# A change to a kernel

A Trainium2 kernel in raw Bass. Each change is traced through the code before it is run; then its result is given, and at the end why.

## The inputs

From the reference program:

~~~python
kernel_name = 'mk_flamingo_gated_d2_seqx_r4_0a4cf0'
~~~

The reference program's inputs, by name, type and shape:

~~~text
x: float32 [2, 1024, 256]
ctx_1024: float32 [2, 77, 256]
mask_BxS2_bf0: bool [2, 77]
g_xattn: float32 [2]
g_ffn: float32 [2]
L0_xattn_Wq: float32 [256, 256]
L0_xattn_bq: float32 [256]
L0_xattn_Wk: float32 [256, 256]
L0_xattn_bk: float32 [256]
L0_xattn_Wv: float32 [256, 256]
L0_xattn_bv: float32 [256]
L0_ffn_w_gate: float32 [768, 256]
L0_ffn_w_up: float32 [768, 256]
L0_ffn_w_down: float32 [256, 768]
L1_xattn_Wq: float32 [256, 256]
L1_xattn_bq: float32 [256]
L1_xattn_Wk: float32 [256, 256]
L1_xattn_bk: float32 [256]
L1_xattn_Wv: float32 [256, 256]
L1_xattn_bv: float32 [256]
L1_xattn_Wo: float32 [256, 256]
L1_xattn_bo: float32 [256]
L1_xattn_logit_scale: float32 [16]
L1_xattn_bias_table: float32 [257, 16]
L1_ffn_w_red: float32 [256, 16]
L1_ffn_wg: float32 [8, 16]
L1_ffn_W1: float32 [8, 256, 512]
L1_ffn_b1: float32 [8, 512]
L1_ffn_W2: float32 [8, 512, 256]
L1_ffn_b2: float32 [8, 256]
~~~

## The kernel

This version passes the check below. Parts that the changes do not touch are left out, as marked.

~~~python
import numpy as np
import concourse.bass as bass
from concourse import mybir
from contextlib import ExitStack
F32 = mybir.dt.float32
BF16 = mybir.dt.bfloat16
I16 = mybir.dt.int16
I32 = mybir.dt.int32
U8 = mybir.dt.uint8
ALU = mybir.AluOpType
ACT = mybir.ActivationFunctionType
AX = mybir.AxisListType
ds = bass.ds
P = 128
NB, S, D = 2, 1024, 256
NT = NB * S // P
TB = S // P
KEYS = 77
CH = D // P
# ... lines 20 to 22 left out
HQK = HQ * KEYS
# ... lines 24 to 36 left out
NEAR = 2
EXT = NEAR * P + KEYS - 1
ROW = D + 2
NMR, RSTD = D, D + 1
KINDS = 5
WHERE = 2
EPS = 1e-5
MAGIC = 1.5 * 2.0 ** 23
U16 = 2.0 ** 16
QMAX = 32767.0
TINY = 1e-12
NEG = -(2.0 ** 126)
NOWHERE = 1 << 20
GATHERS = (1, 1, 2, 4, 4, 4, 4, 3)
AHEAD = 12
MX, MG, MZ, MU, MP = 1, 2, 3, 4, 5
CSC, K1, V1S, WRT_, WGT_, GMS = 1, 2, 3, 4, 5, 6
class Signals:
    def __init__(self, sem):
# ... lines 56 to 63 stand in the diff
        self.ld_ext = sem("ld_ext")
        self.ld_near = sem("ld_near")
        self.keepv_sb = sem("keepv_sb")
        self.ld_w = sem("ld_w")
        self.ld_b = sem("ld_b")
        self.ext_stored = sem("ext_stored")
        self.consts = sem("consts")
        self.pool_consts = sem("pool_consts")
        self.ctxT_ps = sem("ctxT_ps")
        self.ctxT_sb = sem("ctxT_sb")
        self.wq0T_ps = sem("wq0T_ps")
        self.wq0T_sb = sem("wq0T_sb")
        self.k0_ps = sem("k0_ps")
        self.k0_sb = sem("k0_sb")
        self.a0_ps = sem("a0_ps")
        self.a0_sb = sem("a0_sb")
        self.v0_ps = sem("v0_ps")
        self.v0_sb = sem("v0_sb")
        self.els_sb = sem("els_sb")
# ... lines 83 to 94 left out
        self.tg_sb = sem("tg_sb")
# ... lines 96 to 111 left out
        self.xT_ps = sem("xT_ps")
        self.xT_sb = sem("xT_sb")
# ... lines 114 to 197 left out
        self.dve_step = sem("dve_step")
# ... lines 199 to 202 left out
class Chain:
    def __init__(self, eng, sem):
        self.eng, self.sem, self.base, self.n = eng, sem, 0, 0
# ... lines 206 to 211 left out
    def enter(self, i, per):
        self.done, self.per = self.base + self.n, per
        self.base, self.n = self.done + i * per, 0
    def leave(self, times):
        assert self.n == self.per, (self.n, self.per)
        self.base, self.n = self.done + times * self.per, 0
def flamingo_kernel(nc, a, out):
    ctx = ExitStack()
    with ctx:
        def sb(name, shape, dt=F32):
            return ctx.enter_context(nc.sbuf_tensor(name, shape, dt))
        def sem(name):
            return ctx.enter_context(nc.semaphore(name))
        bank = [ctx.enter_context(nc.psum_tensor(f"bank{i}", [P, 512], F32)) for i in range(8)]
        pb = [b[:, :] for b in bank]
        rows_d = nc.dram_tensor("token_rows", [NT * P, ROW], F32).ap()
        ext_d = nc.dram_tensor("bias_by_distance", [H, EXT], F32).ap()
        X = sb("x_rows", [P, NT, ROW])
        YT = sb("yT", [P, CH, NB * S])
        BIGG = sb("big_g", [P, FJ * NB * S])
        BIGU = sb("big_u", [P, FJ * NB * S])
# ... lines 233 to 247 left out
        ident = sb("ident", [P, P])
        flipb = sb("flipb", [P, P], BF16)
        ones = sb("ones", [P, P])
        onesb = sb("onesb", [P, P], BF16)
        before = sb("before", [P, P], BF16)
# ... lines 253 to 256 left out
        warm = sb("warm", [1, 1])
# ... lines 258 to 263 left out
        earlier = sb("earlier", [P, E, E])
# ... lines 265 to 269 left out
        gates = sb("gates", [P, 4])
        tg = sb("tg", [P, 4])
# ... lines 272 to 274 left out
        WV0 = part(BIGU, 1024, [P, CH, D])
        bq0 = sb("bq0", [P, CH])
        bk0 = sb("bk0", [P, CH])
        bv0 = part(BIGU, 8704, [1, D])
        CTXT = part(BIGU, 8960, [P, CH, NB * KEYS])
        WQ0T = part(BIGU, 1536, [P, CH, D])
        K0T = part(BIGU, 2048, [P, CH, NB * KEYS])
        A0 = sb("a0", [P, CH, NB * KEYS])
        V0 = sb("v0", [KEYS, NB, D])
        s0 = part(BIGU, 3072, [P, 4, KEYS])
        R0 = part(BIGU, 3392, [P, NB * KEYS])
# ... lines 286 to 407 left out
        hT = part(YW, 2048, [P, 2, HID])
        res = part(YW, 3072, [P, 2, D])
        ob = part(YW, 3584, [P, 2, D])
        NPB = TB // 2
        FAR = NPB - NEAR // 2
        def position(t):
            return t // TB * TB + (t - NEAR) % TB
        def tile_at(p):
            return p // TB * TB + (p + NEAR) % TB
        s = Signals(sem)
        block = ctx.enter_context(nc.Block())
        @block.sync
        def _(sp):
            def chunks(w):
                return w.rearrange("(c p) n -> p c n", p=P)
            def column(v):
                return v.rearrange("(c p) -> p c", p=P)
            def row(v):
                return v.rearrange("(a n) -> a n", a=1)
# ... lines 427 to 443 stand in the diff
            sp.dma_start(WN[:, 96:144, :].rearrange("p (j q) k -> p j (q k)", j=CH),
                         a["L0_ffn_w_down"].rearrange("(j p) c -> p j c", p=P)).then_inc(s.ld_ffn, 16)
            sp.dma_start(WQ1[:, :, :], chunks(a["L1_xattn_Wq"])).then_inc(s.ld_l1, 16)
            sp.dma_start(WO1[:, :, :], chunks(a["L1_xattn_Wo"])).then_inc(s.ld_l1, 16)
            sp.dma_start(bq1[:, :], column(a["L1_xattn_bq"]), allow_slow_non_contiguous=True).then_inc(s.ld_l1, 16)
            sp.dma_start(bk1[:, :], column(a["L1_xattn_bk"]), allow_slow_non_contiguous=True).then_inc(s.ld_l1, 16)
            sp.dma_start(bo1[:, :], row(a["L1_xattn_bo"]).to_broadcast([P, D])).then_inc(s.ld_l1, 16)
            sp.dma_start(ls[:, :], a["L1_xattn_logit_scale"].rearrange("(h a) -> h a", a=1)).then_inc(s.ld_l1, 16)
            mask = a["mask_BxS2_bf0"].rearrange("b k -> (b k)").rearrange("(a n) -> a n", a=1)
            sp.dma_start(keep8[:, :], mask.to_broadcast([P, NB * KEYS])).then_inc(s.ld_l1, 16)
            sp.dma_start(wg[:, :], a["L1_ffn_wg"]).then_inc(s.ld_l1, 16)
            sp.dma_start(keepc8[:, :], a["mask_BxS2_bf0"].rearrange("b k -> k b"),
                         allow_slow_non_contiguous=True).then_inc(s.ld_l1, 16)
            sp.dma_start(tabT, a["L1_xattn_bias_table"].rearrange("r h -> h r"), allow_slow_non_contiguous=True).then_inc(s.ld_ext, 16)
            sp.wait_ge(s.ext_sb, 1)
            sp.dma_start(ext_d, ext).then_inc(s.ext_stored, 16)
            sp.wait_ge(s.gu_ps, 2 * FJ * NQB)
            sp.dma_start(CTXL, a["ctx_1024"].rearrange("b k d -> k b d")).then_inc(s.ld_late, 16)
            sp.dma_start(WK1, chunks(a["L1_xattn_Wk"])).then_inc(s.ld_late, 16)
# ... lines 463 to 481 left out
            sp.dma_start(rows_t[:, 0:TB, :], X[:, 0:TB, :]).then_inc(s.row_stored, 16)
            sp.dma_start(rows_t[:, TB + NEAR:NT, :], X[:, TB + NEAR:NT, :]).then_inc(s.row_stored, 16)
            sp.wait_ge(s.ln_row, 2)
            sp.dma_start(rows_t[:, TB:TB + NEAR, :], X[:, TB:TB + NEAR, :]).then_inc(s.row_stored, 16)
        @block.gpsimd
        def _(pool):
            c = Chain(pool, s.pool_step)
            c.link(pool.memset(ident[:, :], 0.0))
            c.link(pool.memset(ones[:, :], 1.0))
            c.link(pool.affine_select(out=ident[:, :], in_=ident[:, :], compare_op=ALU.not_equal, fill=1.0,
                                      base=0, pattern=[[-1, P]], channel_multiplier=1))
            pool.tensor_copy(onesb[:, :], ones[:, :])
# ... lines 494 to 497 left out
            pool.memset(warm[:, :], 0.0)
            pool.memset(GM[:, :, :], 0.0)
            pool.memset(mhalf[:, :], -0.5).then_inc(s.consts, 1)
            c.link(pool.affine_select(out=headof[:, :], in_=ones[:, 0:8], compare_op=ALU.is_ge, fill=0.0,
# ... lines 502 to 511 left out
            c.link(pool.affine_select(out=earlier[:, :, :], in_=ones[:, 0:E * E].rearrange("p (a b) -> p a b", a=E),
# ... lines 513 to 524 left out
            pool.tensor_copy(tile_no[:, :, 0:TB - NEAR], turn_b[:, :, NEAR:TB])
            pool.tensor_copy(tile_no[:, :, TB - NEAR:TB], turn_b[:, :, 0:NEAR])
            pool.tensor_copy(vals[:, :, 1], self_i)
            pool.tensor_copy(rank[:, :], rank_i).then_inc(s.pool_consts, 1)
            def rstds(t, mv_ready, done, per):
                pool.wait_ge(mv_ready, t + 4)
                pool.sem_inc(s.pool_past, 1)
                c.link(pool.tensor_scalar(ve[:, :], mv[:, :, 1], EPS, None, ALU.add))
                pool.tensor_tensor(rstd[:, :], ve[:, :], mhalf[:, 0:4], ALU.pow).then_inc(done, 1)
            def rstds_of(a, b, ready, done, n):
                pool.wait_ge(ready, n)
                c.link(pool.tensor_scalar(ve4[:, a:b], mv4[:, a:b, 1], EPS, None, ALU.add))
                pool.tensor_tensor(rstd4[:, a:b], ve4[:, a:b], mhalf[:, a:b], ALU.pow).then_inc(done, 1)
            def quantised(n, part_):
                b = slice(48 * n, 48 * (n + 1))
                if part_ == 0:
                    pool.wait_ge(s.wstep_sb, n + 1)
                    if n:
                        pool.wait_ge(s.wq_sb, n)
                    pool.tensor_tensor(WNI, WN[:, b, :], wrec[:, b].unsqueeze(2).to_broadcast([P, 48, BLK]),
                                       ALU.mult).then_inc(s.wsteps_sb, 1)
                else:
                    pool.wait_ge(s.wround_sb, n + 1)
                    (pool.tensor_tensor(WN[:, b, :], WNI, wscale[:, b].unsqueeze(2).to_broadcast([P, 48, BLK]),
                                              ALU.mult)).then_inc(s.wq_sb, 1)
            def rstds_a(g):
# ... lines 551 to 557 stand in the diff
                if g == 0:
                    pool.wait_ge(s.y_b, 4)
                    quantised(0, 1)
            pool.wait_ge(s.ld_l1, 16 * 9)
            def all_max(n):
                pool.wait_ge(s.am_sb, n)
                k = 2 * (n - 1)
                pool.partition_all_reduce(sc[:, k + 1:k + 2], sc[:, k:k + 1], P,
                                          bass.bass_isa.ReduceOp.max).then_inc(s.ar_sb, 1)
            quantised(1, 0)
            pool.tensor_scalar(mneg[:, :].rearrange("p (b k) -> p b k", b=NB),
                               keep8[:, :].rearrange("p (b k) -> p b k", b=NB)[:, :, ::-1], NEG, None,
                               ALU.mult).then_inc(s.const_sb, 1)
            pool.wait_ge(s.ld_ext, 16)
            c.link(pool.tensor_copy(ext[:, EXT - MAXD + 1:EXT], tabT[:, 0:1].to_broadcast([H, MAXD - 1])))
            pool.tensor_copy(ext[:, 0:EXT - MAXD + 1], tabT[:, 0:EXT - MAXD + 1][:, ::-1]).then_inc(s.ext_sb, 1)
            pool.wait_ge(s.wss_sb, 1)
            pool.tensor_tensor(wss[:, 1:2], wss[:, 0:1], half[:, :], ALU.pow).then_inc(s.wnorm_sb, 1)
            quantised(1, 1)
# ... lines 577 to 584 left out
            for b in range(NB):
                for ci in range(CH):
                    n = (b * CH + ci) * 8
                    last = pool.tensor_tensor(KBD[:, n:n + 8, :],
# ... lines 589 to 597 left out
            pool.tensor_tensor(X[:, :, 0:D], X[:, :, 0:D], bo1[:, :].unsqueeze(1).to_broadcast([P, NT, D]),
# ... lines 599 to 607 left out
            rstds_of(0, TB, s.mv_d, s.rstd_d, TB)
            rstds_of(TB + NEAR, NT, s.mv_d, s.rstd_d, NT - NEAR)
            rstds_of(TB, TB + NEAR, s.mv_d, s.rstd_d, NT)
# ... lines 611 to 623 left out
                pool.wait_ge(s.res_sb, 2 + t + 1)
                pool.indirect_dma_start(out.rearrange("b s d -> (b s) d"),
                                        bass.IndirectOffsetOnAxis(sid[:, t:t + 1], 0),
                                        res[:, t % 2, :], None, bounds_check=NB * S - 1,
                                        oob_is_err=False).then_inc(s.rows_out0 if t % 2 == 0 else s.rows_out1, 16)
            pool.wait_ge(s.row_stored, 16 * 3)
            pool.wait_ge(s.owner_sb, 1)
            for t in range(AHEAD):
                gather(t)
            for t in range(NS):
                rows_out(t)
                if t + AHEAD < NS:
                    gather(t + AHEAD)
            pool.wait_ge(s.rows_out0, 16 * (NS // 2 + 1))
            pool.wait_ge(s.rows_out1, 16 * (NS // 2))
        @block.scalar
        def _(act):
            c = Chain(act, s.act_step)
            def copy(out_, in_, ready, n, done, **k):
# ... lines 643 to 660 stand in the diff
                    act.activation(pa[:, u, :], s0[:, u, :], ACT.Exp, bias=nmax[:, u:u + 1],
                                   accum_out=den[:, g % 2, u:u + 1]).then_inc(s.p0, 1)
            def weights0T(g):
                copy(pTa.rearrange("k u p -> k (u p)"), pb[3][0:KEYS, :], s.pT0_ps, g + 1, s.pT0_sb)
            def y2T_out(g):
                for ci in range(CH):
                    copy(YT[:, ci, g * QB:(g + 1) * QB], pb[6 + ci], s.y2T_ps, CH * g + ci + 1, s.y2T_sb)
            def rounded(n):
# ... lines 669 to 680 stand in the diff
                    rounded(0)
                if g < NT // 4 - 1:
# ... lines 683 to 688 stand in the diff
            y2T_out(2)
            act.wait_ge(s.ld_l1, 16 * 9)
            act.activation(els[:, :], ls[:, :], ACT.Exp).then_inc(s.els_sb, 1)
            for g in range(3):
                copy(FW[:, (3 + g) * 512:(4 + g) * 512], pb[g], s.wT_ps, g + 1, s.wT_sb)
            y2T_out(NT // 4 - 1)
            act.sem_inc(s.gu_sb, FJ)
            for q in range(NQB):
                copy(YT[:, :, q * QB:(q + 1) * QB], YT[:, :, q * QB:(q + 1) * QB], s.tq_y, q + 1, s.nq, bias=-MAGIC)
            act.wait_ge(s.pool_consts, 1)
            def gate_out(q, j):
                copy(GT[:, j, q * QB:(q + 1) * QB], pb[j], s.gu_ps, FJ * q + j + 1, s.gu_sb)
            for q in range(NQB):
                if q == 1:
                    rounded(1)
                if q == 2:
                    rounded(2)
                if q == 3:
                    act.activation(warm[:, :], warm[:, :], ACT.Sigmoid)
                for j in range(FJ):
                    gate_out(q, j)
            for g in range(3):
                copy(FW[:, g * 512:(g + 1) * 512], pb[(6, 7, 0)[g]], s.wT_ps, 3 + g + 1, s.wT_sb)
            act.wait_ge(s.ext_stored, 16)
            act.wait_ge(s.scal_g, 1)
            def up_out(q, first=False):
                for h in range(2):
                    act.wait_ge(s.z_done, 2 * q + h + 1)
                    n3 = ng[:, h, :].rearrange("p (j n) -> p j n", j=3)
                    c.link(act.activation(n3, GT[:, 3 * h:3 * h + 3, ds(q * QB, QB)], ACT.Copy,
                                          scale=sc[:, 13:14]))
                    sigmoid = act.activation(sig[:, h, :], ng[:, h, :], ACT.Sigmoid, scale=sc[:, 12:13])
                    if h:
                        c.link(sigmoid)
                        act.activation(sigi, sig[:, 1, :], ACT.Copy, scale=U16).then_inc(s.sig_done, 1)
                    else:
                        sigmoid.then_inc(s.sig_done, 1)
                    for j in range(3 * h, 3 * h + 3):
                        if j < 2 and first:
                            act.wait_ge(s.um_ps, j + 1)
                        copy(UT_[:, j, ds(q * QB, QB)], pb[j], s.gu_ps, FJ * (NQB + q) + j + 1, s.gu_sb)
# ... lines 730 to 736 left out
            for g in range(3):
                copy(FW[:, (6 + g) * 512:(7 + g) * 512], pb[g], s.wT_ps, 6 + g + 1, s.wT_sb)
            copy(CTXLT, pb[3][:, 0:2 * NB * KEYS].rearrange("p (c n) -> p c n", c=CH), s.ctxL_ps, 1, s.ctxL_sb)
            act.wait_ge(s.scal_z, 1)
            with act.Fori(0, NQB) as q:
                for h in range(2):
                    act.wait_ge(s.p_done, 2 * q + h + 1)
                    act.activation(nz[:, h, :].rearrange("p (j n) -> p j n", j=3),
                                   GT[:, 3 * h:3 * h + 3, ds(q * QB, QB)], ACT.Copy,
                                   scale=sc[:, 22:23] if h else sc[:, 15:16])
                    act.wait_ge(s.scal_u, 1)
                    act.activation(nu[:, h, :].rearrange("p (j n) -> p j n", j=3),
                                   UT_[:, 3 * h:3 * h + 3, ds(q * QB, QB)], ACT.Copy,
                                   scale=sc[:, 17:18]).then_inc(s.nzu_done, 1)
            copy(WRT, pb[6][0:G, 0:D], s.l1_ps, WRT_, s.wrT_sb)
            copy(WGNT[:, :], pb[6][0:G, D:D + E], s.l1_ps, WGT_, s.wgT_sb)
            act.wait_ge(s.keepv_sb, 1)
            for b in range(NB):
                copy(V1[:, b * H:(b + 1) * H, 0:HD], pb[5][0:KEYS, b * D:(b + 1) * D].rearrange("p (n d) -> p n d", d=HD),
                     s.l1_ps, V1S, s.v1_sb, scale=keepv[:, b:b + 1])
            def ints(o, n, k):
                copy(UT_[:, :, ds(o, n)], GT[:, :, ds(o, n)], s.tq_p, k, s.no_done, bias=-MAGIC)
# ... lines 759 to 764 left out
            def y3_out(q):
                for u in range(4):
                    o = position(4 * q + u) * P
                    copy(YT[:, :, o:o + P], pb[4 + u][:, 0:D].rearrange("p (c n) -> p c n", c=CH),
                         s.y3T_ps, 4 + 4 * q + u + 1, s.y3T_sb)
            def y3_out_late(q):
                for k in range(2):
                    o = position(4 * q + 2 * k) * P
                    copy(YT[:, :, o:o + 2 * P].rearrange("p c (u n) -> p u c n", u=2),
# ... lines 774 to 779 left out
            copy(GM[:, :, 0:E], pb[7][:, 0:CH * E].rearrange("p (c e) -> p c e", c=CH), s.l1_ps, GMS, s.gm_sb)
# ... lines 781 to 783 left out
            def weightsT(t, hq, u):
                copy(pT[:, hq * HQ:(hq + 1) * HQ, u * P:(u + 1) * P], pb[6 + u][0:KEYS, :].rearrange("k (h p) -> k h p", h=HQ),
                     s.pT_ps, NQ * t + 2 * hq + u + 1, s.pT_sb)
            def heads_out(t, j):
                copy(oT[:, 2 * j:2 * j + 2, :], pb[j].rearrange("p (a n) -> p a n", a=2), s.oT_ps, t + j + 1, s.oT_sb)
# ... lines 789 to 791 left out
            def exponents(t, hq, u):
                e4 = e_[:, u, hq * HQK:(hq + 1) * HQK]
                act.wait_ge(s.e_sub, NQ * t + 2 * hq + u + 1)
                act.activation(e4, e4, ACT.Exp).then_inc(s.e_exp, 1)
# ... lines 796 to 817 left out
            for b in range(NB):
                pair(b * TB, first=b == 0)
                if b == 0:
                    y3_out_late(NQB - 1)
                with act.Fori(1, FAR) as i:
                    pair(b * TB + 2 * i)
                pair(b * TB + 2 * FAR, last=b == NB - 1)
# ... lines 825 to 827 left out
            def y4T_out(k):
                copy(y4T[:, 2 * k:2 * k + 2, :], pb[(2, 3, 6, 7)[k % 4]].rearrange("p (a d) -> p a d", a=2),
                     s.y4T_ps, 2 * k + 2, s.y4T_sb)
            def logits_out(g):
                copy(lT[:, g, :], pb[(0, 4)[g % 2]][:, 0:P], s.lT_ps, g + 1, s.lT_sb)
# ... lines 833 to 846 left out
            act.activation(EX, LX, ACT.Exp).then_inc(s.ex_sb, 1)
            firsts = [sum(GATHERS[:n]) for n in range(len(GATHERS))]
            def normalised(u, i):
# ... lines 850 to 853 left out
                act.activation(ys[:, u, :], row[:, 0:D], ACT.Identity, scale=row[:, RSTD:RSTD + 1],
                               bias=row[:, NMR:NMR + 1]).then_inc(s.ys_sb, 1)
            def transposed(u, i):
                copy(ysT[:, u, :], pb[u][:, 0:D], s.ysT_ps, 2 * i + u + 1, s.ysT_sb)
# ... lines 858 to 860 left out
            act.activation(warm[:, :], warm[:, :], ACT.Gelu)
# ... lines 862 to 875 left out
            for i in range(NP - 2):
                step(i, (0, 1), (0, 1), (0, 1))
            step(NP - 2, (0, 1), (0, 1), (0,))
            step(NP - 1, (0, 1), (0,), ())
            step(NP, (0,), (), ())
        @block.vector
        def _(dve):
            c = Chain(dve, s.dve_step)
            def stats(tiles, ready, after=None):
                if after is not None:
                    dve.wait_ge(*after)
                    dve.sem_inc(s.dve_past, 1)
                marks = [c.mark(dve.bn_stats(stat[:, u, :], x)) for u, x in enumerate(tiles)]
                dve.wait_ge(s.dve_step, marks[3])
                dve.sem_inc(s.dve_past, 1)
                for u in range(4):
                    dve.bn_aggr(mv[:, u, :], stat[:, u, :]).then_inc(ready, 1)
            def normalise(u, y, x):
                return dve.tensor_scalar(y, x, mv[:, u, 0:1], rstd[:, u:u + 1], ALU.subtract, ALU.mult)
# ... lines 895 to 902 stand in the diff
                    c.mark(dve.bn_stats(stat0[:, u, :], X[:, 4 * g + u, 0:D]))
                dve.wait_ge(s.dve_step, c.base + c.n)
                for u in range(4):
                    dve.bn_aggr(mv4[:, 4 * g + u, :], stat0[:, u, :]).then_inc(s.mv_a, 1)
            def scores0(g):
                b = 4 * g // TB
                dve.wait_ge(s.rstd_a, g + 1)
                if g:
                    dve.wait_ge(s.p0, 4 * g)
                dve.wait_ge(s.s0_ps, g + 1)
                for u in range(4):
                    c.mark(dve.scalar_tensor_tensor(s0[:, u, :], pb[2][:, u * KEYS:(u + 1) * KEYS],
                                                    rstd4[:, 4 * g + u:4 * g + u + 1], R0[:, b * KEYS:(b + 1) * KEYS],
                                                    ALU.mult, ALU.add))
                dve.wait_ge(s.dve_step, c.base + c.n)
                dve.tensor_reduce(nmax[:, :], s0, AX.X, ALU.max, negate=True).then_inc(s.nmax_a, 1)
            def weight_steps(n):
                b = slice(48 * n, 48 * (n + 1))
                c.link(dve.tensor_reduce(wamax[:, b], WN[:, b, :], AX.X, ALU.max, apply_absolute_value=True))
                c.link(dve.tensor_scalar(wscale[:, b], wamax[:, b], 1.0 / 7.0, TINY, ALU.mult, ALU.max))
                dve.reciprocal(wrec[:, b], wscale[:, b]).then_inc(s.wstep_sb, 1)
            def y2_made(g):
                dve.wait_ge(s.rstd_b, g + 1)
                if g:
                    dve.wait_ge(s.y2T_ps, CH * g)
                for u in range(4):
                    normalise(u, y2a[:, u, :], X[:, 4 * g + u, 0:D]).then_inc(s.y_b, 1)
            def y2_largest(g):
                dve.wait_ge(s.y_b, 4 * g + 4)
                c.mark(dve.tensor_reduce(amY[:, g:g + 1], y2a, AX.XY, ALU.max, apply_absolute_value=True))
            dve.wait_ge(s.wq0T_ps, 1)
            c.link(dve.tensor_reduce(wqm, pb[1].rearrange("p (c n) -> p c n", c=CH), AX.X, ALU.add))
            dve.tensor_scalar(wqm, wqm, -1.0 / D, None, ALU.mult).then_inc(s.wqm_sb, 1)
            dve.wait_ge(s.ld_k0, 16 * 3)
            dve.wait_ge(s.k0_ps, 1)
            for ci in range(CH):
# ... lines 939 to 949 stand in the diff
            def attended(g):
                dve.wait_ge(s.p0, 4 * g + 4)
                c.link(dve.reciprocal(rden[:, :], den[:, g % 2, :]))
                for u in range(4):
                    x = X[:, 4 * g + u, 0:D]
                    dve.wait_ge(s.o0_ps, 4 * g + (2 if u < 2 else 4))
                    dve.scalar_tensor_tensor(x, pb[(0 if g == 3 else 4) + u // 2][:, u % 2 * D:(u % 2 + 1) * D], rden[:, u:u + 1], x,
                                             ALU.mult, ALU.add).then_inc(s.x1_done, 1)
            def stats_b(g):
                stats([X[:, 4 * g + u, 0:D] for u in range(4)], s.mv_b, (s.x1_done, 4 * g + 4))
            for g in range(2):
                attended(g)
                stats_b(g)
                scores0(g + 2)
                y2_made(g)
                y2_largest(g)
            attended(2)
            stats_b(2)
            attended(3)
# ... lines 969 to 986 left out
            c.link(dve.tensor_reduce(sc[:, 0:1], amY[:, :], AX.X, ALU.max))
            dve.tensor_scalar(diag[:, :], ident[:, :], sc[:, 0:1], None, ALU.mult).then_inc(s.am_sb, 1)
            dve.wait_ge(s.ar_sb, MX)
            c.link(dve.tensor_reduce(sc[:, 1:2], pb[3][:, 0:P], AX.X, ALU.max))
# ... lines 991 to 1001 left out
            dve.tensor_reduce(wss[:, 0:1], wg2[:, :], AX.X, ALU.add).then_inc(s.wss_sb, 1)
            dve.memset(V1[:, :, HD + 1:VE], 0.0)
            c.link(dve.tensor_scalar(WO1[:, :, :], WO1[:, :, :], tg[:, 1:2], None, ALU.mult))
            dve.tensor_scalar(bo1[:, :], bo1[:, :], tg[:, 1:2], None, ALU.mult).then_inc(s.wo_sb, 1)
# ... lines 1006 to 1011 left out
            c.link(dve.tensor_reduce(nkeep[:, :], kept.rearrange("p (b k) -> p b k", b=NB), AX.X, ALU.add))
# ... lines 1013 to 1018 left out
            with dve.Fori(0, NQB) as q:
                c.enter(q, FJ)
                for j in range(FJ):
                    dve.wait_ge(s.gu_sb, FJ + FJ * q + j + 1)
                    c.mark(dve.tensor_reduce(amG[:, ds(FJ * q + j, 1)], GT[:, j, ds(q * QB, QB)], AX.X, ALU.max,
# ... lines 1024 to 1026 left out
            dve.tensor_reduce(sc[:, 2:3], amG[:, :], AX.X, ALU.max).then_inc(s.am_sb, 1)
# ... lines 1028 to 1051 left out
            def largest_up(q, h, done=0):
                for j in range(3 * h + done, 3 * h + 3):
                    dve.wait_ge(s.gu_sb, FJ + FJ * (NQB + q) + j + 1)
                    c.mark(dve.tensor_reduce(amU[:, ds(FJ * q + j, 1)], UT_[:, j, ds(q * QB, QB)], AX.X, ALU.max,
                                             apply_absolute_value=True))
            def gate_quarter(q, first=False):
                if first:
                    for j in range(2):
                        dve.wait_ge(s.gu_ps, FJ * NQB + j + 1)
                        dve.tensor_reduce(amU[:, j:j + 1], pb[j], AX.X, ALU.max,
# ... lines 1062 to 1080 left out
            dve.tensor_reduce(sc[:, 4:5], amZ[:, :], AX.X, ALU.max).then_inc(s.am_sb, 1)
            dve.tensor_reduce(sc[:, 6:7], amU[:, :], AX.X, ALU.max).then_inc(s.am_sb, 1)
# ... lines 1083 to 1103 left out
            dve.tensor_reduce(sc[:, 8:9], amP[:, :], AX.X, ALU.max).then_inc(s.am_sb, 1)
# ... lines 1105 to 1122 left out
            c.link(dve.tensor_reduce(kmean[:, :, :], K1T[:, :, :].rearrange("p c (b k) -> p c b k", b=NB), AX.X, ALU.add))
# ... lines 1124 to 1130 left out
            scalar(21, sc[:, 19:20], ALU.mult, tg[:, 2:3])
            def x2(t, ps):
                dve.wait_ge(s.dn_ps, t + 1)
                dve.scalar_tensor_tensor(rows(t), ps[:, 0:D], sc[:, 21:22], rows(t),
# ... lines 1135 to 1168 left out
            def quarter(t, k, near=None):
# ... lines 1170 to 1179 left out
                c.link(dve.tensor_reduce(m4, s4, AX.X, ALU.max))
# ... lines 1181 to 1210 left out
            for b in range(NB):
                if b:
                    pair(b * TB, (b - 1) * TB)
                else:
                    first_pair()
                with dve.Fori(1, FAR) as i:
                    c.enter(i - 1, per)
                    pair(b * TB + 2 * i, b * TB + NEAR + 2 * i - 2)
                c.leave(FAR - 1)
                dve.wait_ge(s.near_sb, 1)
                pair(b * TB + 2 * FAR, b * TB + TB - 2, b)
            def router_in(a, b):
                for p in range(a, b):
                    t = tile_at(p)
                    dve.wait_ge(s.rstd_d, 1 if p < TB else 2 if p < NT - NEAR else 3)
                    dve.tensor_scalar(y4[:, p, :], X[:, t, 0:D], mv4[:, t, 0:1], rstd4[:, t:t + 1],
                                      ALU.subtract, ALU.mult).then_inc(s.y_d, 1)
            def ln_rows(a, b):
                dve.tensor_copy(X[:, a:b, RSTD], rstd4[:, a:b])
                return dve.scalar_tensor_tensor(X[:, a:b, NMR], mv4[:, a:b, 0], -1.0, rstd4[:, a:b],
                                                ALU.mult, ALU.mult)
            router_in(0, TB)
            router_in(TB, TB + 2)
            head_out(NT - 2, 0)
            head_out(NT - 2, 1)
            router_in(TB + 2, NT - NEAR)
            residual(NT - 2, (NB - 1) * TB, 0)
            residual(NT - 2, (NB - 1) * TB, 1)
            moments(NT - 2, (NB - 1) * TB)
            ln_rows(0, TB)
            ln_rows(TB + NEAR, NT).then_inc(s.ln_row, 1)
            router_in(NT - NEAR, NT)
            ln_rows(TB, TB + NEAR).then_inc(s.ln_row, 1)
            dve.wait_ge(s.lg_ps, NT // 4)
            lg = pb[1].rearrange("p (t e) -> p t e", e=32)[:, :, 0:E]
            c.link(dve.tensor_reduce(LM[:, :], lg, AX.X, ALU.max))
# ... lines 1247 to 1251 left out
            c.link(dve.tensor_reduce(LM[:, :], OH, AX.X, ALU.max))
            dve.tensor_tensor(OHB[:, :, :], OH, LMB, ALU.is_equal).then_inc(s.oh_sb, 1)
            dve.wait_ge(s.ex_sb, 1)
            c.link(dve.tensor_reduce(coef[:, :], EX, AX.X, ALU.add))
            c.link(dve.reciprocal(coef[:, :], coef[:, :]))
            dve.tensor_scalar(coef[:, :], coef[:, :], tg[:, 3:4], None, ALU.mult).then_inc(s.coef_sb, 1)
            dve.wait_ge(s.cnt_ps, 1)
            c.link(dve.tensor_reduce(tot[:, :], pb[1][:, 0:NT * E].rearrange("p (t e) -> p e t", e=E), AX.X, ALU.add))
# ... lines 1260 to 1263 left out
            c.link(dve.tensor_reduce(start_e[:, :], earlier[:, :, :], AX.X, ALU.add))
# ... lines 1265 to 1267 left out
            c.link(dve.tensor_reduce(LM[:, :], CUM, AX.X, ALU.add))
# ... lines 1269 to 1289 left out
            c.link(dve.tensor_reduce(eslot[:, :], slot[:, :, :], AX.X, ALU.add))
# ... lines 1291 to 1339 left out
        def _(pe):
            def mm(out_, lhsT, rhs, first, last):
                return pe.matmul(out_, lhsT=lhsT, rhs=rhs, start=first, stop=last)
            pe.wait_ge(s.consts, 1)
            pe.wait_ge(s.ld_l0, 16 * 2)
            for ci in range(CH):
                for b in range(NB):
                    o = (ci * NB + b) * KEYS
                    ins = pe.transpose(pb[0][:, o:o + KEYS], CTX[:, b, ci * P:(ci + 1) * P], ident[0:KEYS, 0:KEYS])
            ins.then_inc(s.ctxT_ps, 1)
            for dj in range(CH):
                for ci in range(CH):
                    ins = pe.transpose(pb[1][:, dj * D + ci * P:dj * D + (ci + 1) * P],
                                       WQ0[:, ci, dj * P:(dj + 1) * P], ident[:, :])
            ins.then_inc(s.wq0T_ps, 1)
            def keysT(ps, w, ctx, done):
                for dj in range(CH):
                    for ci in range(CH):
                        ins = mm(ps[:, dj * NB * KEYS:(dj + 1) * NB * KEYS], w[:, ci, dj * P:(dj + 1) * P],
                                 ctx[:, ci, :], ci == 0, ci == CH - 1)
                ins.then_inc(done, 1)
            def values(ps, w, bias, ctx, done):
                for b in range(NB):
                    for ci in range(CH):
                        mm(ps[0:KEYS, b * D:(b + 1) * D], ctx[:, ci, b * KEYS:(b + 1) * KEYS], w[:, ci, :], ci == 0, False)
                    ins = mm(ps[0:KEYS, b * D:(b + 1) * D], ones[0:1, 0:KEYS], bias, False, True)
                ins.then_inc(done, 1)
# ... lines 1367 to 1373 stand in the diff
                    mm(pb[3][:, ci * NB * KEYS:(ci + 1) * NB * KEYS], WQ0T[:, dj, ci * P:(ci + 1) * P], K0T[:, dj, :],
                       dj == 0, dj == CH - 1)
            for dj in range(CH):
# ... lines 1377 to 1395 stand in the diff
                if g:
                    pe.wait_ge(s.nmax_a, g)
                for u in range(4):
                    for ci in range(CH):
                        ins = mm(pb[2][:, u * KEYS:(u + 1) * KEYS], xTa[:, ci, u * P:(u + 1) * P], A0[:, ci, sl],
                                 ci == 0, ci == CH - 1)
                ins.then_inc(s.s0_ps, 1)
            def weights0T(g):
                for u in range(4):
                    pe.wait_ge(s.p0, 4 * g + u + 1)
                    ins = pe.transpose(pb[3][0:KEYS, u * P:(u + 1) * P], pa[:, u, :], ident[:, :])
                ins.then_inc(s.pT0_ps, 1)
            def attended0(g):
                pe.wait_ge(s.pT0_sb, g + 1)
                if g in (1, 2):
                    pe.wait_ge(s.x1_done, 4 * g)
                if g == 3:
                    pe.wait_ge(s.xT_sb, CH * NT // 4)
                for u in range(4):
                    mm(pb[(0 if g == 3 else 4) + u // 2][:, u % 2 * D:(u % 2 + 1) * D], pTa[:, u, :], V0[:, 4 * g // TB, :],
                       True, True).then_inc(s.o0_ps, 1)
            def y2_in(g):
                pe.wait_ge(s.y_b, 4 * g + 4)
                if g:
                    pe.wait_ge(s.y2T_sb, CH * g)
                for ci in range(CH):
# ... lines 1422 to 1441 stand in the diff
            y2_in(1)
            attended0(3)
            y2_in(2)
            WF = TMP[:, 0:4608]
            src = [1536 + j * D + ci * P for ci in range(CH) for j in range(FJ)]
            src += [j * D + ci * P for ci in range(CH) for j in range(FJ)]
            src += [3072 + o * F + j * P for j in range(FJ) for o in range(CH)]
            def weightsT(w, ps):
                for k in range(4):
                    ins = pe.transpose(ps[:, k * P:(k + 1) * P], WF[:, src[4 * w + k]:src[4 * w + k] + P], ident[:, :])
                ins.then_inc(s.wT_ps, 1)
            pe.wait_ge(s.wq_sb, 1)
            pe.wait_ge(s.x1_done, NT)
            for g in range(3):
                weightsT(3 + g, pb[g])
            y2_in(NT // 4 - 1)
            pe.wait_ge(s.am_sb, MX)
            mm(pb[3][:, 0:P], ones[:, :], diag[:, :], True, True).then_inc(s.ar_sb, 1)
            pe.wait_ge(s.wT_sb, 3)
            pe.wait_ge(s.y2T_sb, CH * NQB)
            for n, w in enumerate((WGT, WUT)):
# ... lines 1463 to 1468 left out
                with pe.Fori(0, NQB) as q:
                    if n == 0:
                        pe.wait_ge(s.nq, q + 1)
                    for j in range(FJ):
                        pe.wait_ge(s.gu_sb, FJ * (n * NQB + q) + j + 1)
                        for ci in range(CH):
                            ins = mm(pb[j], w[:, ci, j * P:(j + 1) * P], YT[:, ci, ds(q * QB, QB)], ci == 0, ci == CH - 1)
                        ins.then_inc(s.gu_ps, 1)
            def layer1_operands():
# ... lines 1478 to 1481 left out
                for ci in range(CH):
                    for b in range(NB):
                        o = (ci * NB + b) * KEYS
                        ins = pe.transpose(pb[3][:, o:o + KEYS], CTXL[:, b, ci * P:(ci + 1) * P], ident[0:KEYS, 0:KEYS])
# ... lines 1486 to 1488 left out
                for ci in range(CH):
                    ins = mm(pb[4][:, ci:ci + 1], expand[:, ci * P:(ci + 1) * P], hscale[:, :], True, True)
# ... lines 1491 to 1493 left out
                values(pb[5], WV1, bv1, CTXLT, s.l1_ps)
                for ci in range(CH):
                    ins = pe.transpose(pb[6][0:G, ci * P:(ci + 1) * P], WR[:, ci, :], ident[:, :])
# ... lines 1497 to 1499 left out
                pe.transpose(pb[6][0:G, D:D + E], wgn[:, :], ident[0:E, 0:E]).then_inc(s.l1_ps, 1)
                pe.wait_ge(s.wgT_sb, 1)
                for ci in range(CH):
                    ins = mm(pb[7][:, ci * E:(ci + 1) * E], WRT[:, ci * P:(ci + 1) * P], WGNT[:, :], True, True)
# ... lines 1504 to 1506 left out
            def down_tile(t, ps):
                pe.wait_ge(s.no_done, t + 1 if t < 2 else t // 2 + 2)
                for j in range(FJ):
                    ins = mm(ps[:, 0:D], UT_[:, j, t * P:(t + 1) * P], WDT[:, j, :], j == 0, j == FJ - 1)
# ... lines 1511 to 1516 left out
            def queries(t):
                for dj in range(CH):
                    for ci in range(CH):
                        ins = mm(pb[4][:, dj * 2 * P:(dj + 1) * 2 * P], WQ1[:, ci, dj * P:(dj + 1) * P],
# ... lines 1521 to 1545 left out
            def scores(b, t, hq, near, first):
                cols = slice(hq * HQK, (hq + 1) * HQK)
                ci, n = hq // 2, (b * CH + hq // 2) * 8 + (hq % 2) * HQ
                for u in range(2):
                    ps = pb[2 + u][:, 0:HQK]
                    if hq or not first:
                        pe.wait_ge(s.e_sub, NQ * t + 2 * hq + u - 1)
                    ins = mm(ps, qT[:, ci, u * P:(u + 1) * P], KBD[:, n:n + HQ, :].rearrange("p h k -> p (h k)"), True, True)
                    ins.then_inc(s.s_ps, 1)
            def weightsT(t, hq):
                for u in range(2):
                    pe.wait_ge(s.e_exp, NQ * t + 2 * hq + u + 1)
                    for h in range(HQ):
                        ins = pe.transpose(pb[6 + u][0:KEYS, h * P:(h + 1) * P],
                                           e_[:, u, hq * HQK + h * KEYS:hq * HQK + (h + 1) * KEYS], ident[:, :])
                    ins.then_inc(s.pT_ps, 1)
            def heads(b, t, hq):
                pe.wait_ge(s.pT_sb, NQ * t + 2 * hq + 2)
                for g in range(HQ):
                    h = hq * HQ + g
                    ins = mm(pb[hq // 2][g * VE:(g + 1) * VE, hq % 2 * 2 * P:(hq % 2 + 1) * 2 * P], V1[:, b * H + h, :],
# ... lines 1567 to 1569 left out
            def tokens_back(t):
                pe.wait_ge(s.oT_sb, t + 2)
                for u in range(2):
                    for hq in range(NQ):
                        ins = pe.transpose(pb[(4, 1)[u]][:, hq * P:(hq + 1) * P], oT[:, hq, u * P:(u + 1) * P], ident[:, :])
                    ins.then_inc(s.o_ps, 1)
            def project_in(t):
                for u in range(2):
                    pe.wait_ge(s.att_sb, t + u + 1)
                    for ci in range(CH):
                        ins = pe.transpose(pb[5][:, (CH * u + ci) * P:(CH * u + ci + 1) * P],
                                           att[:, u, ci * P:(ci + 1) * P], ident[:, :])
                ins.then_inc(s.attT_ps, 2)
            def project(t):
                pe.wait_ge(s.attT_sb, t + 2)
                for u in range(2):
                    for ci in range(CH):
                        ins = mm(pb[5][:, u * D:(u + 1) * D], attT[:, u, ci * P:(ci + 1) * P], WO1[:, ci, :],
# ... lines 1588 to 1644 left out
            for b in range(NB):
                if b:
                    pair(b, b * TB, False, b - 1)
                with pe.Fori(1, FAR) as i:
                    pair(b, b * TB + 2 * i, False, b)
                if b == 0:
                    pe.wait_ge(s.y3T_sb, 12)
                pair(b, b * TB + 2 * FAR, True, b, b == NB - 1)
            def y4_in(k):
# ... lines 1654 to 1657 left out
                ps = pb[(2, 3, 6, 7)[k % 4]]
                for u in range(2):
                    pe.wait_ge(s.y_d, 2 * k + u + 1)
                    transposed(ps[:, u * D:(u + 1) * D], y4[:, 2 * k + u, :], s.y4T_ps)
            def logits(g):
# ... lines 1663 to 1665 left out
                for ci in range(CH):
                    for u in range(4):
                        ins = mm(pb[(0, 4)[g % 2]][32 * u:32 * (u + 1), 0:P], GM[:, ci, :],
                                 y4T[:, 4 * g + u, ci * P:(ci + 1) * P], ci == 0, ci == CH - 1)
                ins.then_inc(s.lT_ps, 1)
            def logits_back(g):
                pe.wait_ge(s.lT_sb, g + 1)
                pe.transpose(pb[1][:, g * P:(g + 1) * P], lT[:, g, :], ident[:, :]).then_inc(s.lg_ps, 1)
# ... lines 1674 to 1697 left out
            mm(pb[1][:, 0:NT * E], onesb[:, :], oh, True, True)
            mm(pb[0][:, 0:NT * E], before[:, :], oh, True, False)
            for t in range(NT - 1):
                n = NT - 1 - t
                ins = mm(pb[0][:, (t + 1) * E:NT * E].rearrange("p (t e) -> p t e", e=E), onesb[:, :],
# ... lines 1703 to 1705 left out
            for t in range(NT):
                pe.wait_ge(s.at_row_sb, t // 4 + 1)
                ins = mm(pb[7][:, 0:WHERE * NS], AT_ROW[:, t, :], PLACE[:, t, :], t == 0, t == NT - 1)
            ins.then_inc(s.owner_ps, 1)
            pe.wait_ge(s.place_sb, 2)
            for t in range(NT):
                ins = mm(pb[6][:, 0:(KINDS - WHERE) * NS], AT_ROW[:, t, :], SHARE[:, t, :], t == 0, t == NT - 1)
# ... lines 1713 to 1720 left out
            def layer1(u, i):
                e = pe.value_load(EXPS[0:1, ds(2 * i + u, 1)], min_val=0, max_val=E - 1)
                pe.wait_ge(s.ysT_sb, 2 * i + u + 1)
                for ci in range(CH):
                    ins = mm(pb[2 + u], ysT[:, u, ci * P:(ci + 1) * P], W1f[:, ds(e * (CH * HID) + ci * HID, HID)],
                             ci == 0, ci == CH - 1)
                ins.then_inc(s.h_ps, 1)
            def hiddenT(u, i):
                pe.wait_ge(s.gelu_sb, 2 * i + u + 1)
                for j in range(HJ):
                    ins = pe.transpose(pb[4 + u][:, j * P:(j + 1) * P], hb[:, u, j * P:(j + 1) * P], ident[:, :])
                ins.then_inc(s.hT_ps, 1)
            def layer2(u, i):
# ... lines 1734 to 1736 left out
                for j in range(HJ):
                    ins = mm(pb[6 + u][:, 0:D], hT[:, u, j * P:(j + 1) * P], W2f[:, ds(e * (HJ * D) + j * D, D)],
# ... lines 1739 to 1776 left out
~~~

## The check

Each version is built for the chip and then run in the instruction-level simulator with its race detector on. The run must end, and the outputs must be finite and agree with the reference within bounds. A version can fail by a data race, a semaphore race, a deadlock, NaN or inf, wrong values, a read of memory that it has not written, or a refusal by the build. The simulator fills memory that was never written with NaN and refuses most reads of bytes that still belong to an earlier tile. The race detector takes semaphore waits and drains, with what follows from them, as order. Queue order serves between TensorE's matmuls and transposes, except in the row-tile case below; on another engine it does not order a compute instruction's write after an earlier compute instruction's read, whatever the distance. It also counts as data races, when nothing orders them, two engines on one PSUM bank and 32-partition quadrant, reads included; two matmuls from different row tiles of one tiling mode into one bank and quadrant; and two Pool instructions in which different Q7 cores both read or both write the same 16 partitions, the cores being counted from each operand's start partition. A wait on an engine's compute instruction covers its earlier compute instructions. Most reads of SBUF or PSUM bytes last written under another tensor's name are refused, padding included.

## Change 1, to the kernel above

~~~diff
--- before.py
+++ after.py
@@ -56,8 +56,7 @@
         self.ld_l0 = sem("ld_l0")
         self.ld_k0 = sem("ld_k0")
         self.ld_v0 = sem("ld_v0")
-        self.ld_x = sem("ld_x")
-        self.ld_x1 = sem("ld_x1")
+        self.ld_x = [sem(f"ld_x{g}") for g in range(NT // 4)]
         self.ld_gate = sem("ld_gate")
         self.ld_ffn = sem("ld_ffn")
         self.ld_l1 = sem("ld_l1")
@@ -427,17 +426,20 @@
             sp.dma_start(CTX, a["ctx_1024"].rearrange("b k d -> k b d")).then_inc(s.ld_l0, 16)
             sp.dma_start(WQ0, chunks(a["L0_xattn_Wq"])).then_inc(s.ld_l0, 16)
             sp.dma_start(WK0, chunks(a["L0_xattn_Wk"])).then_inc(s.ld_k0, 16)
+            def tokens(g):
+                b, t = 4 * g // TB, 4 * g % TB
+                sp.dma_start(X[:, 4 * g:4 * g + 4, 0:D],
+                             a["x"][b].rearrange("(t p) d -> p t d", p=P)[:, t:t + 4, :]).then_inc(s.ld_x[g], 16)
+            tokens(0)
             sp.dma_start(bk0[:, :], column(a["L0_xattn_bk"]), allow_slow_non_contiguous=True).then_inc(s.ld_k0, 16)
             sp.dma_start(bq0[:, :], column(a["L0_xattn_bq"]), allow_slow_non_contiguous=True).then_inc(s.ld_k0, 16)
-            def tokens(b):
-                sp.dma_start(X[:, b * TB:(b + 1) * TB, 0:D],
-                             a["x"][b].rearrange("(t p) d -> p t d", p=P)).then_inc((s.ld_x, s.ld_x1)[b], 16)
-            tokens(0)
+            tokens(1)
+            tokens(2)
             sp.dma_start(WV0, chunks(a["L0_xattn_Wv"])).then_inc(s.ld_v0, 16)
+            tokens(3)
             sp.dma_start(bv0, row(a["L0_xattn_bv"])).then_inc(s.ld_v0, 16)
             for n, g in enumerate(("g_xattn", "g_ffn")):
                 sp.dma_start(gates[:, 2 * n:2 * n + 2], row(a[g]).to_broadcast([P, 2])).then_inc(s.ld_v0, 16)
-            tokens(1)
             for n, w in enumerate(("L0_ffn_w_gate", "L0_ffn_w_up")):
                 sp.dma_start(WN[:, n * 48:(n + 1) * 48, :].rearrange("p (j q) k -> p j (q k)", j=FJ),
                              a[w].rearrange("(j p) c -> p j c", p=P)).then_inc((s.ld_gate, s.ld_ffn)[n], 16)
@@ -551,7 +553,7 @@
                 rstds_of(4 * g, 4 * g + 4, s.mv_a, s.rstd_a, 4 * g + 4)
             for g in range(NT // 4):
                 rstds_a(g)
-            pool.wait_ge(s.v0_ps, 1)
+            pool.wait_ge(s.v0_ps, NB)
             quantised(0, 0)
             for g in range(NT // 4):
                 rstds(4 * g, s.mv_b, s.rstd_b, 2)
@@ -643,18 +645,18 @@
                 act.wait_ge(ready, n)
                 act.activation(out_, in_, ACT.Copy, **k).then_inc(done, 1)
             act.wait_ge(s.consts, 1)
+            act.activation(warm[:, :], warm[:, :], ACT.Exp)
             copy(CTXT, pb[0][:, 0:2 * NB * KEYS].rearrange("p (c n) -> p c n", c=CH), s.ctxT_ps, 1, s.ctxT_sb)
             act.wait_ge(s.wqm_sb, 1)
             for dj in range(CH):
                 act.activation(WQ0T[:, dj, :], pb[1][:, dj * D:(dj + 1) * D], ACT.Identity,
                                bias=wqm[:, dj:dj + 1]).then_inc(s.wq0T_sb, 1)
-            act.wait_ge(s.ld_v0, 16 * 4)
-            act.activation(tg[:, :], gates[:, :], ACT.Tanh).then_inc(s.tg_sb, 1)
-            copy(A0[:, :, :], pb[3][:, 0:2 * NB * KEYS].rearrange("p (c n) -> p c n", c=CH), s.a0_ps, 1, s.a0_sb)
-            copy(R0, pb[3][:, 320:320 + NB * KEYS], s.a0_ps, 1, s.a0_sb)
             def xT_out(g):
                 for ci in range(CH):
                     copy(xTa[:, ci, :], pb[ci], s.xT_ps, CH * g + ci + 1, s.xT_sb)
+            xT_out(0)
+            copy(A0[:, :, :], pb[3][:, 0:2 * NB * KEYS].rearrange("p (c n) -> p c n", c=CH), s.a0_ps, 1, s.a0_sb)
+            copy(R0, pb[3][:, 320:320 + NB * KEYS], s.a0_ps, 1, s.a0_sb)
             def weights0(g):
                 act.wait_ge(s.nmax_a, g + 1)
                 for u in range(4):
@@ -669,12 +671,14 @@
                 act.wait_ge(s.wsteps_sb, n + 1)
                 c.link(act.activation(WNI, WNI, ACT.Copy, bias=MAGIC))
                 act.activation(WNI, WNI, ACT.Copy, bias=-MAGIC).then_inc(s.wround_sb, 1)
-            xT_out(0)
+            def values0(b):
+                copy(V0[:, b, :], pb[(4, 6)[b]][0:KEYS, 0:D], s.v0_ps, b + 1, s.v0_sb, scale=tg[0:KEYS, 0:1])
+            xT_out(1)
+            act.wait_ge(s.ld_v0, 16 * 4)
+            act.activation(tg[:, :], gates[:, :], ACT.Tanh).then_inc(s.tg_sb, 1)
             weights0(0)
             act.wait_ge(s.tg_sb, 1)
-            copy(V0[:, :, :], pb[4][0:KEYS, :].rearrange("p (b n) -> p b n", b=NB), s.v0_ps, 1, s.v0_sb,
-                 scale=tg[0:KEYS, 0:1])
-            xT_out(1)
+            values0(0)
             for g in range(NT // 4):
                 weights0T(g)
                 if g == 1:
@@ -683,6 +687,8 @@
                     weights0(g + 1)
                 if g < NT // 4 - 2:
                     xT_out(g + 2)
+                if g == 0:
+                    values0(1)
                 if g == 1:
                     y2T_out(0)
             y2T_out(1)
@@ -895,8 +901,7 @@
             def rows(t):
                 return X[:, ds(t, 1), 0:D].rearrange("p a d -> p (a d)")
             def moments0(g):
-                if g % 2 == 0:
-                    dve.wait_ge((s.ld_x, s.ld_x1)[g // 2], 16)
+                dve.wait_ge(s.ld_x[g], 16)
                 if g:
                     dve.wait_ge(s.mv_a, 4 * g)
                 for u in range(4):
@@ -939,11 +944,10 @@
                 ins = dve.tensor_scalar(K0T[:, ci, :], pb[2][:, ci * NB * KEYS:(ci + 1) * NB * KEYS],
                                         bk0[:, ci:ci + 1], D ** -0.5, ALU.add, ALU.mult)
             ins.then_inc(s.k0_sb, 1)
-            for g in range(3):
+            for g in range(NT // 4):
                 moments0(g)
             dve.wait_ge(s.a0_sb, 2)
             scores0(0)
-            moments0(3)
             dve.wait_ge(s.ld_gate, 16)
             weight_steps(0)
             scores0(1)
@@ -1367,7 +1371,20 @@
             pe.wait_ge(s.ctxT_sb, 1)
             pe.wait_ge(s.ld_k0, 16 * 3)
             keysT(pb[2], WK0, CTXT, s.k0_ps)
+            def transposed(ps, y, done):
+                for ci in range(CH):
+                    ins = pe.transpose(ps[:, ci * P:(ci + 1) * P], y[:, ci * P:(ci + 1) * P], ident[:, :])
+                ins.then_inc(done, 1)
+            def x_in(g):
+                pe.wait_ge(s.ld_x[g], 16)
+                if g:
+                    pe.wait_ge(s.xT_sb, CH * g)
+                for ci in range(CH):
+                    for u in range(4):
+                        ins = pe.transpose(pb[ci][:, u * P:(u + 1) * P], X[:, 4 * g + u, ci * P:(ci + 1) * P], ident[:, :])
+                    ins.then_inc(s.xT_ps, 1)
             pe.wait_ge(s.wq0T_sb, CH)
+            x_in(0)
             pe.wait_ge(s.k0_sb, 1)
             for ci in range(CH):
                 for dj in range(CH):
@@ -1377,19 +1394,10 @@
                 ins = mm(pb[3][:, 320:320 + NB * KEYS], bq0[:, dj:dj + 1].to_broadcast([P, P]), K0T[:, dj, :],
                          dj == 0, dj == CH - 1)
             ins.then_inc(s.a0_ps, 1)
-            def transposed(ps, y, done):
+            def values0(b, ps):
                 for ci in range(CH):
-                    ins = pe.transpose(ps[:, ci * P:(ci + 1) * P], y[:, ci * P:(ci + 1) * P], ident[:, :])
-                ins.then_inc(done, 1)
-            def x_in(g):
-                if g % 2 == 0:
-                    pe.wait_ge((s.ld_x, s.ld_x1)[g // 2], 16)
-                if g:
-                    pe.wait_ge(s.xT_sb, CH * g)
-                for ci in range(CH):
-                    for u in range(4):
-                        ins = pe.transpose(pb[ci][:, u * P:(u + 1) * P], X[:, 4 * g + u, ci * P:(ci + 1) * P], ident[:, :])
-                    ins.then_inc(s.xT_ps, 1)
+                    mm(ps[0:KEYS, 0:D], CTXT[:, ci, b * KEYS:(b + 1) * KEYS], WV0[:, ci, :], ci == 0, False)
+                mm(ps[0:KEYS, 0:D], ones[0:1, 0:KEYS], bv0, False, True).then_inc(s.v0_ps, 1)
             def scores0(g):
                 sl = slice(4 * g // TB * KEYS, (4 * g // TB + 1) * KEYS)
                 pe.wait_ge(s.xT_sb, CH * (g + 1))
@@ -1422,20 +1430,24 @@
                     for u in range(4):
                         ins = pe.transpose(pb[6 + ci][:, u * P:(u + 1) * P], y2a[:, u, ci * P:(ci + 1) * P], ident[:, :])
                     ins.then_inc(s.y2T_ps, 1)
-            x_in(0)
             pe.wait_ge(s.a0_sb, 2)
             scores0(0)
+            x_in(1)
             pe.wait_ge(s.ld_v0, 16 * 4)
-            values(pb[4], WV0, bv0, CTXT, s.v0_ps)
-            x_in(1)
+            values0(0, pb[4])
             for g in range(3):
-                weights0T(g)
+                if g:
+                    weights0T(g)
                 scores0(g + 1)
                 if g == 0:
-                    pe.wait_ge(s.v0_sb, 1)
+                    weights0T(0)
+                if g in (0, 2):
+                    pe.wait_ge(s.v0_sb, g // 2 + 1)
                 attended0(g)
                 if g < 2:
                     x_in(g + 2)
+                if g == 0:
+                    values0(1, pb[6])
                 if g == 1:
                     y2_in(0)
             weights0T(3)
~~~

### Trace

1. The hunks, in order.
- Signals: `ld_x`, `ld_x1` become a list of four semaphores, two more in all.
- sync: the X load is cut into four `tokens(g)` DMAs of four tiles each and interleaved with the weight loads.
- Pool: the wait before `quantised(0, 0)` becomes `v0_ps >= NB` (2).
- ACT: a `warm` Exp is added; `xT_out(0)` moves before the A0/R0 copies, `xT_out(1)` before tanh and `weights0(0)`; V0 is evacuated by two `values0(b)` copies from banks 4 and 6.
- DVE: `moments0` waits on `ld_x[g]`; all four run before `scores0(0)`.
- PE: `x_in(0)` moves before the A0 products, `x_in(1)` before the values; `values0(0, pb[4])` and `values0(1, pb[6])` are separate; `scores0(1)` goes before `weights0T(0)`; the `v0_sb` waits become 1 at g=0 and 2 at g=2.

2. Load counts. `ld_k0` receives WK0, bk0, bq0: 48, as waited. `ld_v0` receives WV0, bv0 and two gates: 64, as waited. Each `ld_x[g]` gets one 16. `tokens(g)`: g=0 gives b=0,t=0; g=1 gives b=0,t=4; g=2 gives b=1,t=0; g=3 gives b=1,t=4, into X tiles 4g..4g+3. Correct and disjoint. PE and DVE each wait for the matching semaphore. With one DMA per semaphore, no mixed increments can meet a wait.

3. Warm activation. `pool.memset(warm...)` precedes the `mhalf` memset that increments `consts`, and ACT waits on that. The later Sigmoid on `warm` follows waits such as `a0_ps`, which depend on `ctxT_sb`, incremented after the Exp. The reuse is ordered.

4. Does early `x_in(0)` overwrite banks still being read? It writes banks 0 and 1. Bank 0 held the context transpose; PE waited for `ctxT_sb >= 1`. Bank 1 held Wq transposed, read by the DVE reduce and by two ACT copies. DVE's reduce comes before `wqm_sb`, ACT waits for that, and PE waits `wq0T_sb >= 2`. Both readers are finished. `ident` is covered by `consts`.

5. xTa earlier. `xT_out(0)` waits `xT_ps` 1 and 2, and PE issued `keysT` and all WQ0/CTX transposes before those, so these reads are covered. Still live for the A0 and R0 products are WQ0T (BIGU 1536 to 2048), K0T (from 2048) and bq0. The placement of xTa is in the left-out lines, so an overlap cannot be tested. The printed lines show none.

6. A0 phase. PE waits `k0_sb`; DVE supplies it after `k0_ps`, independent of ACT's new order. PE writes bank 3 and increments `a0_ps`; ACT then makes A0 and R0, `a0_sb` = 2. ACT's preceding `xT_out(0)` needs only `x_in(0)`, already issued. No cycle.

7. First scores. PE waits `a0_sb` 2 and `xT_sb` 2, writes bank 2 (DVE's K0T read closed by `k0_sb`), giving `s0_ps` 1. `x_in(1)` waits `ld_x[1]` and `xT_sb` 2, writes banks 0 and 1, giving `xT_ps` 3 and 4. ACT's `xT_out(1)` overwrites xTa only after `xT_ps` 3, which comes behind the `scores0(0)` matmuls, so their reads are covered.

8. DVE's moments. `stat0` is reused: `moments0(1)` waits `mv_a` 4, `(2)` 8, `(3)` 12, from its own completed `bn_aggr`s. Pool waits 4, 8, 12, 16. The slices of `mv4` are disjoint. `c.base + c.n` follows code order outside any loop, so moving `moments0(3)` only renumbers it. `scores0(0)` then waits `rstd_a` 1, which Pool gives without any new dependence.

9. ACT to the first value copy. After `xT_out(1)` it waits `ld_v0` 64, does tanh, then `weights0(0)` on `nmax_a` 1, giving `p0` 1 to 4, then `tg_sb` 1, and `values0(0)` on `v0_ps` 1. PE reaches `values0(0, pb[4])` after `x_in(1)` with no need of `p0`. Its three matmuls form one group: start at ci=0, stop at the bias. Shape is 77 by 256 on both sides.

10. PE trip g=0. `scores0(1)` waits `xT_sb` 4 (available from `xT_out(1)`) and `nmax_a` 1, so DVE has finished bank 2. `weights0T(0)` waits `p0` 1 to 4 and writes bank 3, whose A0/R0 reads were closed by `a0_sb` 2. Then `v0_sb` 1 closes the ACT read of bank 4, and `pT0_sb` 1 arrives from ACT's loop. `attended0(0)` writes banks 4 and 5 and reads `V0[:, 0, :]`, which is written. `x_in(2)` waits `xT_sb` 4, giving `xT_ps` 5 and 6. `values0(1, pb[6])` gives `v0_ps` 2.

11. ACT trip g=0: `weights0T(0)` on `pT0_ps` 1; `weights0(1)` on `nmax_a` 2; `xT_out(2)` on 5 and 6; `values0(1)` on `v0_ps` 2. Is there a cycle? `nmax_a` 2 needs DVE `scores0(1)`: `p0` 4, `s0_ps` 2, `ld_gate`, `rstd_a` 2, all available. PE's `values0(1)` needs `xT_sb` 4 and `pT0_sb` 1, both earlier on ACT. No cycle. `pa` is overwritten only after `pT0_ps` 1, so its transposes are done.

12. Bank 6: does `y2_in(0)` overwrite it before ACT's `values0(1)` reads it? `y2_in(0)` has no `y2T_sb` wait. At g=1 PE runs `weights0T(1)`, `scores0(2)`, `attended0(1)`, the last waiting `pT0_sb >= 2`. ACT increments that to 2 in its g=1 `weights0T`, after `values0(1)`. A wait on an engine's compute instruction covers its earlier compute instructions, so the bank 6 read has finished.

13. V0 readers. g=1 uses index 4//8=0, covered by `v0_sb` 1. g=2 uses 8//8=1 and waits `v0_sb` 2; g=3 uses index 1 after it. `pTa` is overwritten after `pT0_ps` 2, behind `attended0(0)`. Bank 4 at g=1 waits `x1_done` 4.

14. Longer life of WV0, bv0 and CTXT. Pool's scratch write in `quantised(0, 0)` now waits `v0_ps` 2, after the second group's reads. Pool then serves `rstds` for `mv_b`; `v0_ps` 2 depends on nothing from there, so no cycle. ACT's `rounded(0)` at g=1 waits `wsteps_sb` 1, which Pool can now give. DVE's `y2_made(0)` and ACT's `pTa` copy can precede the second group's reads; whether `y2a` or `pTa` share those bytes stands in left-out lines. Nothing printed shows an overlap.

15. X in place. DVE `attended(g)` writes X tiles after `o0_ps`, which PE increments behind `x_in(g)` for g=0 to 3 (x_in(3) at g=1, attended0(3) later). DVE's own `bn_stats` reads are closed by its `dve_step` waits.

16. Remaining names. `transposed` is defined earlier in the same function; `values` still serves layer 1. Two extra semaphores: the Trainium skill's overview gives 256 per core, of which some are reserved; the printed numbering of Signals has fewer than 150 lines, so the two likely fit.

17. Weighing. No fault is reached. The riskiest access is `values0(1, pb[6])`, read by ACT and then overwritten by `y2_in(0)`; `pe.wait_ge(s.pT0_sb, g + 1)` at g=1 closes it. The residual doubt is buffer overlap in the unprinted layout. The forecast is a pass.

Verdict before the run: it passes the check (chance of passing: 84 in 100).

### Result

The version passed the check. It also gave the right result on a Trainium2 chip.

## Why change 1 passed

A near version failed with a data race:

~~~text
PsumBankConflict: PSUM bank conflict (core 0): PE WRITE(bank1) and the earlier DVE READ(bank1) both use PSUM bank 1, partitions 0-31, and nothing orders them: the earlier instruction is DVE instruction #1 and engine PE is only synchronized with DVE instructions through #0.
Prior Instruction I-1318 : DVE TensorReduce wait:S[wq0T_ps]>=1 out=[dt.float32@big_u_set+3552:[[12288, 128], [1, 2]]] in=[dt.float32@bank1_set:[[512, 128], [256, 2], [1, 256]]] op=AluOpType.add axis=AxisListType.X  update:S[dve_step]++1
[cut]
~~~

From that version to this one:

~~~diff
--- before.py
+++ after.py
@@ -1384,6 +1384,6 @@
                         ins = pe.transpose(pb[ci][:, u * P:(u + 1) * P], X[:, 4 * g + u, ci * P:(ci + 1) * P], ident[:, :])
                     ins.then_inc(s.xT_ps, 1)
+            pe.wait_ge(s.wq0T_sb, CH)
             x_in(0)
-            pe.wait_ge(s.wq0T_sb, CH)
             pe.wait_ge(s.k0_sb, 1)
             for ci in range(CH):
~~~

The change moves `x_in(0)` from behind the A0 products to just after `pe.wait_ge(s.wq0T_sb, CH)`. Its transposes write `pb[0]` and `pb[1]`, and bank 1 still holds the Wq transposes. DVE reads that bank in the `tensor_reduce` into `wqm`, and ACT reads it in the two `Identity` activations into `WQ0T`. The wait closes both: the linked reduce precedes the `tensor_scalar` that raises `wqm_sb`, ACT waits for `wqm_sb`, and only its two activations bring `wq0T_sb` to 2.

In the near version `x_in(0)` stands above that wait. The message names the result: the PE write to bank 1 against DVE TensorReduce I-1318, which waits only for `wq0T_ps`, with PE synchronized through DVE instruction #0 and the reduce being #1. ACT's reads would likely lose their order too; the message does not name them. In the kernel before the change, `x_in(0)` came after this wait and the `k0_sb` wait.

The deciding rule is that two engines on one PSUM bank and 32-partition quadrant need an order, reads included. It comes from the check and the message, and the Trainium skill's PSUM page describes the same collision as a hardware error. This version passed the simulator and gave the right result on the chip; the near version on a chip is not run.

The trace in hindsight. The forecast was right. Step 4 decided it: it lists both bank 1 readers and follows `wqm_sb` and `wq0T_sb` to the PE wait. The last step instead ranked `values0(1, pb[6])` as riskiest; its closure through `pT0_sb` 2 holds.

Step 14 is false where it says "DVE's `y2_made(0)`" and the `pTa` copy "can precede the second group's reads". `y2_made(0)` waits `rstd_b` 1, which Pool raises only after `pool.wait_ge(s.v0_ps, NB)`, so it follows those reads. For the `pTa` copy the statement is true.

Steps 5 and 14 left the placement of `xTa`, `y2a` and `pTa` open, in left-out lines. The pass settles that the detector found no unordered overlap there.

To carry over. When a PE write into a PSUM bank is moved earlier, list every engine that still reads the bank's old contents, and check that a wait ahead of the new position covers each of them, directly or through a chain of semaphores.
